# A change to a kernel

A Trainium2 kernel in Tile. Each change is traced through the code before it is run; then its result is given, and at the end why.

## The inputs

From the reference program:

~~~python
kernel_name = 'mk_gnn_resnorm_d1_gnn_r8_5393a1'
~~~

The reference program's inputs, by name, type and shape:

~~~text
x: float32 [6250, 128]
src: int32 [206250]
dst: int32 [206250]
edge_attr_32: float32 [206250, 32]
edge_attr_32_n2: float32 [206250, 32]
edge_weight: float32 [206250]
L0_gnn_rad_W1: float32 [32, 128]
L0_gnn_rad_b1: float32 [128]
L0_gnn_rad_W2: float32 [128, 128]
L0_gnn_rad_b2: float32 [128]
L0_gnn_sph_W1: float32 [32, 128]
L0_gnn_sph_b1: float32 [128]
L0_gnn_sph_W2: float32 [128, 128]
L0_gnn_sph_b2: float32 [128]
L0_gnn_Wq: float32 [128, 128]
L0_gnn_Wk: float32 [128, 128]
L0_gnn_Wv: float32 [128, 128]
~~~

## The kernel

This version passes the check below.

~~~python
import math
from contextlib import ExitStack
import numpy as np
import concourse.bass as bass
import concourse.tile as tile
from concourse import mybir
from concourse.bass import ds
from concourse.masks import make_identity
from concourse._compat import with_exitstack
F32 = mybir.dt.float32
BF16 = mybir.dt.bfloat16
U8 = mybir.dt.uint8
I32 = mybir.dt.int32
AF = mybir.ActivationFunctionType
OP = mybir.AluOpType
AX = mybir.AxisListType
PSUM = bass.MemoryType.PSUM
DRAM = bass.MemoryType.DRAM
SP = mybir.EngineType.SP
WAIT = mybir.DependencyInfo(mybir.DependencyClass.Sync, mybir.DependencyReason.DATA)
P = 128
N = 6250
D = 128
HEADS = 8
HD = D // HEADS
R = 32
E = 206250
GT = 16
QT = 4
NQ = GT // QT
NG = math.ceil(E / (P * GT))
NT = NG * GT
EG = P * GT
EQ = P * QT
QUADS = math.ceil(E / EQ)
NB = math.ceil(N / P)
NBC = 7
ROWS = (NB + 1) * P
W = 32
LB = 4
U = 6
XU = 6
MSGS = 7
RING = 10
CHECK = 20
XL = 3
NEIGHBORS = 16.0
EPS = 1e-5
SCALE = 1.0 / (math.sqrt(HD) * NEIGHBORS)
@with_exitstack
def gnn_kernel(ctx, tc, x, src, dst, weight, edges, rad_W1, rad_b1, rad_W2, rad_b2,
               sph_W1, sph_b1, sph_W2, sph_b2, Wq, Wk, Wv, out):
    nc = tc.nc
    const = ctx.enter_context(tc.tile_pool(name="const", bufs=1))
    dram = ctx.enter_context(tc.tile_pool(name="dram", bufs=1, space=DRAM))
    kv_tab = dram.tile([NB * P, 2 * D], F32, name="kv_tab")
    rel_lin = dram.tile([NT, P], BF16, name="rel_lin")
    acc = dram.tile([ROWS, D], F32, name="acc")
    wkv = const.tile([P, 2 * D], F32, name="wkv")
    wq = const.tile([P, D], F32, name="wq")
    dst_i = const.tile([P, NT], I32, name="dst_i")
    src_i = const.tile([P, NT], I32, name="src_i")
    src_x = const.tile([P, math.ceil(XU * U / GT) * GT], I32, name="src_x")
    scale = const.tile([P, NT], F32, name="scale")
    w1 = const.tile([P, D], F32, name="w1")
    w2 = const.tile([P, 2, D], F32, name="w2")
    b1 = const.tile([P, 2], F32, name="b1")
    b2 = const.tile([P, 2], F32, name="b2")
    bsum = const.tile([P, 1], F32, name="bsum")
    brow = const.tile([3, QT, D], BF16, name="brow")
    onesb = const.tile([3, P], BF16, name="onesb")
    ident = const.tile([P, P], F32, name="ident")
    col = const.tile([P, P], F32, name="col")
    row = const.tile([P, 1], F32, name="row")
    roww = const.tile([P, 1], F32, name="roww")
    ones = const.tile([P, P], F32, name="ones")
    eps = const.tile([P, 1], F32, name="eps")
    rel = const.tile([P, NT], F32, name="rel")
    gb_i = const.tile([1, NG], I32, name="gb_i")
    off = const.tile([P, NG, NQ], F32, name="off")
    rowq = const.tile([P, NG], F32, name="rowq")
    rowp = const.tile([P, NG], F32, name="rowp")
    gb = const.tile([P, NG], F32, name="gb")
    step = const.tile([P, NG - 1], F32, name="step")
    ends = const.tile([P, 8], F32, name="ends")
    general = const.tile([1, 1], I32, name="general")
    gp = ctx.enter_context(tc.tile_pool(name="group", bufs=2))
    ep = ctx.enter_context(tc.tile_pool(name="edge", bufs=2))
    aux = ctx.enter_context(tc.tile_pool(name="aux", bufs=1, space=PSUM))
    side = aux.tile([P, QT * P], F32, name="side")
    colp, rowwp = side[:, :P], side[:, P:P + 1]
    alphas = side[:, 2 * P:2 * P + U * HEADS].rearrange("p (t h) -> p t h", h=HEADS)
    def unit_of(name, bufs, width=D):
        return ep.tile([P, U, width], F32, name=name, bufs=bufs)
    def gather(o, table, index):
        return nc.gpsimd.indirect_dma_start(
            out=o, out_offset=None, in_=table,
            in_offset=bass.IndirectOffsetOnAxis(ap=index, axis=0))
    turn_of_quads = ((0, 0), (0, 1), (0, 2), (1, 0), (0, 3), (1, 2), (1, 1), (2, 0), (1, 3), (2, 1), (2, 2), (2, 3))
    order = [(b + g) * NQ + j for b in range(0, NG, 3) for g, j in turn_of_quads if (b + g) * NQ + j < QUADS]
    order[-7:] = [*range((NG - 2) * NQ, (NG - 1) * NQ), QUADS - 1, QUADS - 3, QUADS - 2]
    units = []
    for a, *rest in (order[i:i + 3] for i in range(0, len(order), 3)):
        units.append([a * QT + t for t in range(QT)])
        if rest:
            b, c = rest
            units[-1] += [b * QT, b * QT + 1]
            units.append([c * QT + t for t in range(QT)] + [b * QT + 2, b * QT + 3])
    UNITS = len(units)
    layers = [[(unit[0] // QT, 0), (unit[0] // QT, 1)] for unit in units]
    for v in range(1, UNITS, 2):
        b = units[v][-1] // QT
        layers[max(v - 2, 0)].append((b, 0))
        layers[v - 1].append((b, 1))
    group_of = [[t // GT for t in unit] for unit in units]
    first = [min(v for v in range(UNITS) if g in group_of[v]) for g in range(NG)]
    last = [max(v for v in range(UNITS) if g in group_of[v]) for g in range(NG)]
    place_of = {t: (v, k) for v, unit in enumerate(units) for k, t in enumerate(unit)}
    r_of = {}
    feats_of, relb_of, act_of, kv_of, hot_of, hotT_of, x_of, q_of, msg_of = ({} for _ in range(9))
    po_of, part_of, to_of, tot_of, xT_of, y0_of, kq_of, pick_of, pq_of, pw_of = ({} for _ in range(10))
    def tiles_in(ps, v):
        return ps.rearrange("p (t d) -> p t d", d=D)[:, :len(units[v])]
    def gathers(v, mark=None):
        kv = unit_of("kv", RING, 2 * D)
        for k, t in enumerate(units[v]):
            o = gather(kv[:, k, :], kv_tab, src_i[:, t:t + 1])
            if mark is not None and k == 0:
                tc.add_manual_dep(o.ins, mark.ins.name, WAIT, reason="no gather ahead of TensorE")
        kv_of[v] = kv
    def load_feats(g):
        feats_of[g] = gp.tile([P, EG // 2], F32, name="feats", bufs=3)
        nc.sync.dma_start(feats_of[g], edges[g])
    def quads_in(g):
        return min(NQ, QUADS - g * NQ)
    def load_rel(g):
        relb_of[g] = gp.tile([P, EQ], BF16, name="relb")
        r = rel_lin[g * GT:(g + 1) * GT, :].rearrange("(j t) e -> j (t e)", j=NQ)
        nc.sync.dma_start(relb_of[g], r[:, None, :].to_broadcast([NQ, W, EQ]))
    def pick(g):
        n = quads_in(g)
        pick_of[g] = gp.tile([P, NQ, W], F32, name="pick")
        nc.vector.tensor_tensor(
            pick_of[g][:, :n, :], colp[:, None, :W].to_broadcast([P, n, W]),
            off[:, g, :n, None].to_broadcast([P, n, W]), op=OP.is_equal)
    def turn_q(g, pt):
        n = quads_in(g)
        o = nc.tensor.matmul(pt[:, :n * W], x_of[g], pick_of[g][:, :n, :], start=True, stop=True)
        xT_of[g] = gp.tile([P, P], F32, name="xT")
        return o, lambda: nc.vector.tensor_copy(xT_of[g][:, :n * W], pt[:, :n * W])
    def make_q(g, pt):
        n = quads_in(g) * W
        o = nc.tensor.matmul(pt[:n, :D], xT_of[g][:, :n], wq, start=True, stop=True)
        q_of[g] = gp.tile([P, D], F32, name="q")
        return o, lambda: nc.vector.tensor_copy(q_of[g][:n, :], pt[:n, :D])
    def one_hots_T(g):
        hotT_of[g] = gp.tile([P, EQ], F32, name="hotT")
        nc.vector.tensor_tensor(hotT_of[g], relb_of[g], rowwp.to_broadcast([P, EQ]),
                                op=OP.is_equal)
    def rows_from(table, at):
        return table.bitcast(U8).rearrange("n b -> (n b)")[ds(at, P * D * 4)].rearrange(
            "(p b) -> p b", p=P)
    def load_x(g):
        r_of[g] = nc.values_load(gb_i[:1, g:g + 1], engines=(SP,), min_val=0, max_val=(N - P) * D * 4,
                                 skip_runtime_bounds_check_because="the table is clamped to it")
        x_of[g] = gp.tile([P, D], F32, name="x", bufs=XL + 4)
        nc.sync.dma_start(x_of[g].bitcast(U8), rows_from(x, r_of[g]))
    manual = ctx.enter_context(ExitStack())
    manual.enter_context(tc.manual_schedule())
    nc.sync.dma_start(src_x, src[:, :math.ceil(XU * U / GT) * GT])
    nc.scalar.dma_start(wkv[:, :D], Wk)
    nc.scalar.dma_start(wkv[:, D:], Wv)
    nc.scalar.dma_start(wq, Wq)
    make_identity(nc, ident)
    nc.gpsimd.iota(col, pattern=[[1, P]], base=0, channel_multiplier=0,
                   allow_small_or_imprecise_dtypes=True)
    nc.gpsimd.iota(row, pattern=[[1, 1]], base=0, channel_multiplier=1,
                   allow_small_or_imprecise_dtypes=True)
    nc.vector.memset(ones, 1.0)
    nc.vector.memset(eps, EPS)
    lit = const.tile([P, 1], F32, name="lit")
    nc.scalar.activation(lit, eps, AF.Silu)
    nc.vector.memset(ends, 0.0)
    nc.vector.memset(onesb, 1.0)
    with tc.tile_pool(name="nodes", bufs=1) as nodes, \
            tc.tile_pool(name="nodes_ps", bufs=2, space=PSUM) as nps:
        chunks = [(c, min(QT, NB - c)) for c in range(0, NB, QT)]
        xs_of = {}
        smalls = []
        for i, (w, b, bb) in enumerate(((rad_W2, rad_b1, rad_b2), (sph_W2, sph_b1, sph_b2))):
            smalls += [(w2[:, i, :], w), (b1[:, i:i + 1], b[:, None]), (b2[:, i:i + 1], bb[:, None])]
        for i, w in enumerate((rad_W1, sph_W1, rad_W1, sph_W1)):
            smalls.append((w1[i * R:(i + 1) * R, :], w))
        def load_nodes(k):
            c, n = chunks[k]
            xs = ep.tile([P, EQ], F32, name=("act", "act_b")[k % 2], bufs=4).rearrange("p (t d) -> p t d", d=D)
            xs_of[k, "nodes"] = xs
            full = min(n, N // P - c)
            if full > 0:
                nc.sync.dma_start(xs[:, :full, :],
                                  x[c * P:(c + full) * P, :].rearrange("(p n) d -> p n d", p=P))
            if full < n:
                nc.vector.memset(xs[:, full, :], 0.0)
                nc.sync.dma_start(xs[:N - (c + full) * P, full, :], x[(c + full) * P:, :])
        def gather_x(v):
            xs_of[v, "x"] = xs = unit_of("msg", MSGS)
            for k, t in enumerate(units[v]):
                gather(xs[:, k, :], x, src_x[:, t:t + 1])
        def turn(k, a, n):
            pt = nps.tile([P, QT, P], F32, name="pt", bufs=3)
            for i in range(n):
                nc.tensor.transpose(pt[:, i, :], xs_of[k][:, a + i, :], ident)
            xT_of[k, a] = nodes.tile([P, QT, P], F32, name="xT", bufs=4)
            nc.scalar.activation(xT_of[k, a][:, :n, :], pt[:, :n, :], AF.Copy)
        def k_and_v(k, a, n):
            if a == 0:
                kv_of[k] = unit_of("kv", RING, 2 * D)
            for h in range(0, n, 2):
                m = min(2, n - h)
                pk = nps.tile([P, 2, 2 * D], F32, name="pk", bufs=3)
                for i in range(m):
                    nc.tensor.matmul(pk[:, i, :], xT_of[k, a][:, h + i, :], wkv, start=True, stop=True)
                nc.vector.tensor_copy(kv_of[k][:, a + h:a + h + m, :], pk[:, :m, :])
            return kv_of[k]
        def store(k, kvs):
            c, n = chunks[k]
            nc.sync.dma_start(kv_tab[c * P:(c + n) * P, :].rearrange("(p n) d -> p n d", p=P),
                              kvs[:, :n, :])
        weights = nodes.tile([P, NT], F32, name="weights")
        qb = nodes.tile([P, NG, NQ], F32, name="qb")
        relT = nodes.tile([P, math.ceil(NT / P), P], BF16, name="relT")
        df = nodes.tile([1, NG * NQ], F32, name="df")
        b_in = nodes.tile([3, 2, D], F32, name="b_in")
        b_left = nodes.tile([3, D], F32, name="b_left")
        b_part = nodes.tile([3, D], BF16, name="b_part")
        b_all = nodes.tile([3, D], F32, name="b_all")
        b_row = nodes.tile([3, 3], F32, name="b_row")
        for i, b in enumerate((rad_b2, sph_b2)):
            smalls.append((b_in[:, i, :], b[None, :].to_broadcast([3, D])))
        def bias_rows():
            nc.vector.tensor_tensor(b_left, b_in[:, 0, :], b_in[:, 1, :], op=OP.add)
            for i in range(3):
                nc.vector.tensor_copy(b_part, b_left)
                nc.vector.tensor_scalar(b_row[:, i:i + 1], row[:3], float(i), None, op0=OP.is_equal)
                if i == 0:
                    nc.vector.tensor_scalar(b_all, b_part, b_row[:, 0:1], None, op0=OP.mult)
                else:
                    nc.vector.scalar_tensor_tensor(b_all, b_part, b_row[:, i:i + 1], b_all,
                                                   op0=OP.mult, op1=OP.add)
                if i < 2:
                    nc.vector.tensor_tensor(b_left, b_left, b_part, op=OP.subtract)
            nc.vector.tensor_copy(brow, b_all[:, None, :].to_broadcast([3, QT, D]))
        def firsts():
            nc.vector.tensor_copy(df, dst_i[:1, ::QT])
        def starts():
            pq = nps.tile([P, NG * NQ], F32, name="pb", bufs=1)
            nc.tensor.matmul(pq, ones[:1, :], df, start=True, stop=True)
            nc.vector.tensor_scalar(qb.rearrange("p g j -> p (g j)"), pq, float(N - W), 0.0,
                                    op0=OP.min, op1=OP.max)
        def receivers(part):
            g = slice(part * NG // 4, (part + 1) * NG // 4)
            t = slice(g.start * GT, g.stop * GT)
            relv = rel[:, t].rearrange("p (g j t) -> p g j t", j=NQ, t=QT)
            nc.vector.tensor_copy(rel[:, t], dst_i[:, t])
            nc.vector.tensor_tensor(
                relv, relv, qb[:, g, :, None].to_broadcast([P, g.stop - g.start, NQ, QT]),
                op=OP.subtract)
        def tables():
            nc.vector.tensor_scalar(gb, qb[:, :, 0], float(N - P), None, op0=OP.min)
            nc.vector.tensor_scalar(gb_i, gb[:1], float(D * 4), None, op0=OP.mult)
            load_x(0)
            for j in range(NQ):
                b = slice(j * W, (j + 1) * W)
                nc.vector.tensor_scalar(roww[b, :], row[b, :], float(j * W), None, op0=OP.subtract)
                nc.vector.tensor_tensor(rowq[b], qb[b, :, j], gb[b], op=OP.subtract)
            nc.vector.tensor_scalar(rowq, rowq, roww, None, op0=OP.add)
            nc.vector.tensor_tensor(off, gb[:, :, None].to_broadcast([P, NG, NQ]), qb, op=OP.subtract)
            nc.vector.tensor_scalar(off, off, row, None, op0=OP.add)
            nc.vector.tensor_copy(rowwp, roww)
            nc.vector.tensor_copy(colp, col)
        def steps():
            nc.vector.tensor_tensor(step, gb[:, 1:], gb[:, :NG - 1], op=OP.subtract)
            nc.vector.tensor_scalar(rowp[:, 1:], step, -1.0, row, op0=OP.mult, op1=OP.add)
            nc.vector.memset(rowp[:, :1], -1.0)
        def turn_rel(t):
            n = min(P, NT - t)
            pt = nps.tile([P, QT, P], F32, name="pt", bufs=3)
            nc.tensor.transpose(pt[:n, 0, :], rel[:, t:t + n], ident)
            nc.scalar.activation(relT[:n, t // P, :], pt[:n, 0, :], AF.Copy)
        def store_rel(a, b):
            for i, n in ((slice(a, min(b, NT // P)), P), (slice(NT // P, b), NT % P)):
                if i.start < i.stop:
                    t = slice(i.start * P, i.start * P + (i.stop - i.start) * n)
                    nc.sync.dma_start(rel_lin[t, :].rearrange("(n p) e -> p n e", p=n), relT[:n, i, :])
        def first_rel():
            turn_rel(0)
            store_rel(0, 1)
        AHEAD = RING - 2
        beside = {3: [firsts], 4: [starts], 5: [lambda: receivers(0)], 6: [tables],
                  7: [first_rel], 11: [steps]}
        q0 = []
        def first_q(f):
            q0.append(nps.tile([P, NG * NQ], F32, name="pb", bufs=1)[:, :D])
            f(0, q0[-1])[1]()
        n = len(chunks)
        beside.update({n + 1: [lambda: pick(0)], n + 2: [lambda: first_q(turn_q)],
                       n + 3: [lambda: one_hots_T(0)], n + 4: [lambda: first_q(make_q)], n + 5: [bias_rows]})
        for part in range(1, 4):
            beside.setdefault(7 + part, []).append(lambda part=part: receivers(part))
        for v in range(XU):
            gather_x(v)
        warm = nps.tile([P, NG * NQ], F32, name="pb", bufs=1)
        for _ in range(12):
            nc.tensor.transpose(warm[:, :P], ident, ident)
        for k in range(8):
            load_nodes(k)
            if k == 5:
                nc.sync.dma_start(dst_i, dst)
        work = [((k, "nodes"), 0, n) for k, (c, n) in enumerate(chunks)]
        for v in range(XU):
            work += [((v, "x"), a, min(QT, U - a)) for a in range(0, U, QT)]
        turn(*work[0])
        turn(*work[1])
        for i, (k, a, n) in enumerate(work):
            if i + 2 < len(work):
                turn(*work[i + 2])
            kvs = k_and_v(k, a, n)
            for o, w in smalls[i:i + 1]:
                nc.scalar.dma_start(o, w)
            if i >= len(chunks):
                kv_of[k[0]] = kvs
                t = (i - len(chunks) + 1) * P
                if t < NT:
                    turn_rel(t)
                for f in beside.get(i, []):
                    f()
                continue
            store(i, kvs)
            if i + 8 < len(chunks):
                load_nodes(i + 8)
            if i == 4:
                nc.sync.dma_start(src_i, src)
            for f in beside.get(i, []):
                f()
            if i == len(chunks) - 1:
                load_rel(0)
                load_feats(0)
                nc.sync.dma_start(weights, weight)
        for v in range(XU, AHEAD):
            gathers(v)
        nc.vector.tensor_tensor(bsum, b2[:, 0:1], b2[:, 1:2], op=OP.add)
        store_rel(1, math.ceil(NT / P))
        full = UNITS // 8 * 8
        for v in list(range(8)) + list(range(full, UNITS)):
            for k in range(0, len(units[v]), QT):
                m = min(QT, len(units[v]) - k)
                i, t = v * U + k, units[v][k]
                o, w = scale[:, i:i + m], weights[:, t:t + m]
                if v < 8:
                    o, w = (a[:, :full * U].rearrange("p (c t) -> p c t", t=8 * U)[:, :, b:b + m]
                            for a, b in ((scale, i), (weights, t)))
                nc.vector.tensor_scalar(o, w, SCALE, None, op0=OP.mult)
    with tc.tile_pool(name="ps", bufs=1, space=PSUM) as pp:
        def one_hots(g):
            hot_of[g] = gp.tile([P, GT, W], F32, name="hot", bufs=3)
            nc.vector.tensor_tensor(
                hot_of[g], rel[:, g * GT:(g + 1) * GT, None].to_broadcast([P, GT, W]),
                colp[:, None, :W].to_broadcast([P, GT, W]), op=OP.is_equal)
        readers = {}
        def after(o, mark, reason):
            tc.add_manual_dep(o.ins, mark.ins.name, WAIT, reason=reason)
        def behind(o, *banks):
            for bank in banks:
                if bank in readers:
                    after(o, readers.pop(bank), "a bank has one user at a time")
        def hidden_of(ph, k, q, i):
            g, j = divmod(q, NQ)
            r, c = 2 * R * (j // 2) + i * R, EQ * (j % 2)
            o = nc.tensor.matmul(ph[:, k, :], w1[r:r + R, :], feats_of[g][r:r + R, c:c + EQ],
                                 start=True, stop=True)
            behind(o, "ph%d" % k)
        def q_at_edges(v, part):
            for k in part:
                t = units[v][k]
                g, j = divmod(t // QT, NQ)
                b = slice(j * W, (j + 1) * W)
                o = nc.tensor.matmul(tiles_in(pq_of[v], v)[:, k], hotT_of[g][b, t % QT * P:(t % QT + 1) * P],
                                     q_of[g][b, :], start=True, stop=True)
                behind(o, "pq%d" % (k // QT))
        def hidden(s, v=None):
            ph = pp.tile([P, 3, EQ], F32, name="ph", bufs=1)
            for k, (q, i) in enumerate(layers[s][:3]):
                if v is not None and k == 2:
                    q_at_edges(v, range(QT))
                hidden_of(ph, k, q, i)
            if v is not None:
                q_at_edges(v, range(len(layers[s][:3]) // 3 * QT, len(units[v])))
            return ph
        def silu(ps, k, q, i):
            act = ep.tile([P, EQ], F32, name="act" if k < 2 else "act_b", bufs=4)
            readers["ph%d" % k] = nc.scalar.activation(act, ps[:, k, :], AF.Silu, bias=b1[:, i:i + 1])
            act_of[q, i] = act
        def silus(s, ph):
            for k, (q, i) in enumerate(layers[s][:3]):
                silu(ph, k, q, i)
        def weigh(v):
            n = len(units[v])
            for k in range(0, n, QT):
                m = min(QT, n - k) * D
                o = nc.tensor.matmul(pw_of[v][:, k * D:k * D + m], onesb,
                                     brow.rearrange("p t d -> p (t d)")[:, :m], start=True, stop=False)
                behind(o, "pw%d" % (k // QT))
            for k, t in enumerate(units[v]):
                for i in range(2):
                    o = nc.tensor.matmul(tiles_in(pw_of[v], v)[:, k],
                                         act_of[t // QT, i][:, t % QT * P:(t % QT + 1) * P], w2[:, i, :],
                                         start=False, stop=(i == 1 and k in (QT - 1, n - 1)))
            return o
        def multiply(v):
            kq_of[v] = unit_of("kq", 2)
            n = len(units[v])
            o = nc.vector.tensor_tensor(kq_of[v][:, :n], tiles_in(pq_of[v], v), kv_of[v][:, :n, :D],
                                        op=OP.mult)
            readers["pq0"] = readers["pq1"] = o
        def weigh_scores(v):
            m = kq_of[v][:, :len(units[v])]
            o = nc.vector.tensor_tensor(m, tiles_in(pw_of[v], v), m, op=OP.mult)
            readers["pw0"] = readers["pw1"] = o
        def scores(v):
            n = len(units[v])
            alpha = alphas[:, :n, :]
            nc.vector.tensor_reduce(alpha, kq_of[v][:, :n].rearrange("p t (h e) -> p t h e", e=HD),
                                    AX.X, OP.add)
            nc.vector.tensor_tensor(alpha, alpha,
                                    scale[:, v * U:v * U + n, None].to_broadcast([P, n, HEADS]), op=OP.mult)
            return alpha
        def messages(v, alpha):
            n = len(units[v])
            msg_of[v] = unit_of("msg", MSGS)
            nc.vector.tensor_tensor(
                msg_of[v][:, :n].rearrange("p t (h e) -> p t h e", e=HD),
                kv_of[v][:, :n, D:].rearrange("p t (h e) -> p t h e", e=HD),
                alpha[:, :, :, None].to_broadcast([P, n, HEADS, HD]), op=OP.mult)
        def message(t):
            v, k = place_of[t]
            return msg_of[v][:, k, :]
        def sum_quads(g, po, bank):
            for t in range(QT):
                for j in range(NQ):
                    o = nc.tensor.matmul(po[j * W:(j + 1) * W, :], hot_of[g][:, j * QT + t, :],
                                         message(g * GT + j * QT + t), start=(t == 0), stop=(t == QT - 1))
                    behind(o, bank)
            return o
        def wide_one_hots(q):
            t = slice(q * QT, (q + 1) * QT)
            d = gp.tile([P, QT], F32, name="d", bufs=NQ)
            nc.vector.tensor_copy(d, dst_i[:, t])
            nc.vector.tensor_scalar(d, d, gb[:, q // NQ:q // NQ + 1], None, op0=OP.subtract)
            hot_of[q, "wide"] = ep.tile([P, EQ], F32, name="wide", bufs=3).rearrange(
                "p (t r) -> p t r", r=P)
            nc.vector.tensor_tensor(hot_of[q, "wide"], d[:, :, None].to_broadcast([P, QT, P]),
                                    colp[:, None, :].to_broadcast([P, QT, P]), op=OP.is_equal)
        def sum_wide(po, t, start=False, stop=False):
            q = t // QT
            return nc.tensor.matmul(po, hot_of[q, "wide"][:, t % QT, :], message(t),
                                    start=start, stop=stop)
        def place(g):
            to = to_of[g] = gp.tile([P, 2, P], F32, name="to" if g < NG - 1 else "to_end",
                                    bufs=2 if g < NG - 1 else 1)
            if g < NG - 1:
                nc.vector.tensor_scalar(to[:, 0, :], colp, rowq[:, g:g + 1], None, op0=OP.is_equal)
            nc.vector.tensor_scalar(to[:, 1, :], colp, rowp[:, g:g + 1], None, op0=OP.is_equal)
        def part_sums(g, po):
            n = quads_in(g) * W
            part_of[g] = gp.tile([P, D], F32, name="part")
            return nc.vector.tensor_copy(part_of[g][:n, :], po[:n, :])
        def sum_group(g, ph, bank):
            n, part, to = quads_in(g) * W, part_of[g], to_of[g]
            o = nc.tensor.matmul(ph, to[:n, 0, :], part[:n, :], start=True, stop=(g == 0))
            behind(o, bank)
            if g:
                nc.tensor.matmul(ph, to[:, 1, :], tot_of[g - 1], start=False, stop=True)
            tot_of[g] = gp.tile([P, D], F32, name="tot")
        def totals(g, ph):
            nc.vector.tensor_copy(tot_of[g], ph)
            return add_x(g, ph)
        def first_of(g):
            return max(g - (g - (NG - LB)) % LB, 0)
        def add_x(g, total):
            start = first_of(g)
            if g == start:
                y0_of[g] = (gp.tile([P, LB, D], F32, name="y0"), gp.tile([P, LB, 2], F32, name="mv"))
            return nc.vector.tensor_tensor(y0_of[start][0][:, g - start, :], total, x_of[g], op=OP.add)
        def moments(g):
            y0, mv = y0_of[first_of(g)]
            k = g - first_of(g)
            st = gp.tile([P, 6], F32, name="st")
            nc.vector.bn_stats(st, y0[:, k, :])
            nc.vector.bn_aggr(mv[:, k, :], st)
        def roots(a, b):
            start = first_of(a)
            sd = gp.tile([P, LB], F32, name="sd")
            nc.scalar.activation(sd[:, :b - a], y0_of[start][1][:, a - start:b - start, 1], AF.Sqrt,
                                 bias=eps)
            return sd
        def shifts(a, b, sd):
            start, n = first_of(a), b - a
            rs = gp.tile([P, LB], F32, name="rs")
            nc.vector.reciprocal(rs[:, :n], sd[:, :n])
            shift = gp.tile([P, LB], F32, name="shift")
            nc.vector.scalar_tensor_tensor(shift[:, :n], y0_of[start][1][:, a - start:b - start, 0], -1.0,
                                           rs[:, :n], op0=OP.mult, op1=OP.mult)
            return rs, shift
        def apply(a, b, rs, shift):
            for g in range(a, b):
                y = y0_of[first_of(g)][0][:, g - first_of(g), :]
                nc.scalar.activation(y, y, AF.Identity, scale=rs[:, g - a:g - a + 1],
                                     bias=shift[:, g - a:g - a + 1])
                written.append((g, y))
        def normalize(a, b, sd):
            apply(a, b, *shifts(a, b, sd))
        def statistics(g):
            moments(g)
            if g < NG - LB and first_of(g + 1) > g:
                a, b, v, made = first_of(g), g + 1, last[g] + 3, []
                beside.setdefault(v + 1, []).append(lambda: made.append(roots(a, b)))
                at(v + 1, lambda: made.append(shifts(a, b, made[0])))
                beside.setdefault(v + 2, []).append(lambda: apply(a, b, *made[1]))
        def write_rows(n=1):
            for _ in range(min(n, len(written))):
                g, y = written.pop(0)
                nc.sync.dma_start(rows_from(out, r_of.pop(g)), y.bitcast(U8))
        def outside(o, values, low, high):
            lo = gp.tile([values.shape[0], 2], F32, name="lo", bufs=2)
            nc.vector.tensor_reduce(lo[:, 0:1], values, AX.X, OP.min)
            nc.vector.tensor_reduce(lo[:, 1:2], values, AX.X, OP.max)
            nc.vector.tensor_scalar(lo[:, 0:1], lo[:, 0:1], float(low), None, op0=OP.is_lt)
            nc.vector.scalar_tensor_tensor(o, lo[:, 1:2], float(high), lo[:, 0:1],
                                           op0=OP.is_gt, op1=OP.add)
        checks = [lambda: outside(ends[:, 0:1], rel, 0, W - 1),
                  lambda: outside(ends[:, 1:2], rowq, 0, P - 1),
                  lambda: outside(ends[:, 2:3], step, 0, P),
                  lambda: outside(ends[:, 3:4], gb[:, :1], 0, 0),
                  lambda: outside(ends[:, 4:5], gb[:, NG - 1:], N - P, N - P)]
        def verdict(ps):
            pe = ps[:1, U * D:U * D + 8]
            o = nc.tensor.matmul(pe, ones[:, :1], ends, start=True, stop=True)
            behind(o, "pw1")
            def read():
                found = gp.tile([1, 1], F32, name="found")
                o = nc.vector.tensor_reduce(found, pe, AX.X, OP.add)
                nc.vector.tensor_scalar(general, found, 0.0, None, op0=OP.is_gt)
                return o
            return read
        written = []
        G = NG - 1
        tasks, beside = {}, {}
        def at(v, f):
            tasks.setdefault(v, []).append(f)
        turns = {first[g] - 2: g for g in range(1, NG)}
        makes = {first[g] - 1: g for g in range(1, NG)}
        last_slot = [max(s for s in range(UNITS) for q, _ in layers[s] if q // NQ == g) for g in range(NG)]
        sums = {last[g] + 2: g for g in range(G - 1)}
        closes = {last[g] + 3: g for g in range(G - 1)}
        for g in range(NG):
            if first[g] - 4 >= 0:
                at(first[g] - 4, lambda g=g: pick(g))
            if g < G:
                at(first[g] + 2, lambda g=g: one_hots(g))
                at(last[g] + 1 if g < G - 1 else last[g], lambda g=g: place(g))
            if g < G - 1:
                at(last[g] + 3, lambda g=g: statistics(g))
            if g >= XL:
                at(first[g] - 8, lambda g=g: load_x(g))
                at(last_slot[g - 3], lambda g=g: load_feats(g))
            if g >= 2:
                at(max(first[g - 2] - 1, 0), lambda g=g: load_rel(g))
        for i, f in enumerate(checks):
            at(first[CHECK] + 2 * i, f)
        judged = next(v for v in range(first[CHECK] + 2 * len(checks) + 1, UNITS)
                      if v not in sums and v not in closes)
        for i in range(3):
            at(first[G - 2] + i, lambda q=G * NQ + (0, 2, 1)[i]: wide_one_hots(q))
        at(first[G - 1], lambda: place(G))
        pick(1)
        ph = hidden(0)
        for g in range(1, 3):
            load_feats(g)
            load_x(g)
        load_rel(1)
        silus(0, ph)
        for q, i in layers[0][3:]:
            hidden_of(ph, 2, q, i)
            silu(ph, 2, q, i)
        mark = None
        for v in range(UNITS - 2):
            pq_of[v] = pp.tile([P, 2 * EQ], F32, name="pq", bufs=1)
            after_q, after_w = [], []
            for k, (at_v, f) in enumerate(((turns, turn_q), (makes, make_q))):
                if v in at_v:
                    o, copy = f(at_v[v], pq_of[v][:, (U + k) * D:(U + k + 1) * D])
                    behind(o, "pq1")
                    after_q.append(copy)
            ph = hidden(v + 1, v)
            pw_of[v] = pp.tile([P, 2 * EQ], F32, name="pw", bufs=1)
            small = [pw_of[v][:, (U + k) * D:(U + k + 1) * D] for k in range(2)]
            if v in sums:
                g = sums[v]
                sum_quads(g, small[0], "pw1")
                after_w.append(lambda g=g: part_sums(g, small[0]))
            if v in closes:
                g = closes[v]
                sum_group(g, small[1], "pw1")
                after_w.append(lambda g=g: totals(g, small[1]))
            if v == judged:
                after_w.append(verdict(pw_of[v]))
            past, mark = mark, weigh(v)
            silus(v + 1, ph)
            for f in beside.get(v, []):
                f()
            if v + AHEAD < UNITS:
                gathers(v + AHEAD, past)
            multiply(v)
            for f in after_q:
                readers["pq1"] = f()
            if v in makes:
                one_hots_T(makes[v])
            weigh_scores(v)
            for f in after_w:
                readers["pw1"] = f()
            messages(v, scores(v))
            for f in tasks.get(v, []):
                f()
            write_rows()
            if v == first[G - 1]:
                n = nc.values_load(general, min_val=0, max_val=1)
        a, b = UNITS - 2, UNITS - 1
        pq_of[a] = pp.tile([P, 2 * EQ], F32, name="pq", bufs=1)
        ph = hidden(b, a)
        pw_of[a] = pp.tile([P, 2 * EQ], F32, name="pw", bufs=1)
        weigh(a)
        silus(b, ph)
        end = pp.tile([P, 3, EQ], F32, name="ph", bufs=1)
        sum_quads(G - 1, end[:, 0, :D], "ph0")
        wide = [t for unit in units for t in unit if t // GT == G]
        po = end[:, 2, :D]
        for t in wide:
            if place_of[t][0] < a:
                o = sum_wide(po, t, start=(t == wide[0]))
                behind(o, "ph2")
        multiply(a)
        part_sums(G - 1, end[:, 0, :D])
        pq_of[b] = pp.tile([P, 2 * EQ], F32, name="pq", bufs=1)
        q_at_edges(b, range(QT))
        sum_group(G - 1, end[:, 1, :D], "ph1")
        weigh_scores(a)
        pw_of[b] = pp.tile([P, 2 * EQ], F32, name="pw", bufs=1)
        weigh(b)
        sd = roots(G - 3, G - 1)
        normalize(G - 3, G - 1, sd)
        write_rows()
        messages(a, scores(a))
        totals(G - 1, end[:, 1, :D])
        moments(G - 1)
        for t in wide:
            if place_of[t][0] == a:
                sum_wide(po, t)
        nc.tensor.matmul(po, to_of[G][:, 1, :], tot_of[G - 1], start=False, stop=False)
        write_rows()
        sd = roots(G - 1, G)
        multiply(b)
        normalize(G - 1, G, sd)
        write_rows()
        weigh_scores(b)
        messages(b, scores(b))
        for t in units[b]:
            sum_wide(po, t, stop=(t == units[b][-1]))
        add_x(G, po)
        moments(G)
        sd = roots(G, G + 1)
        rs = gp.tile([P, LB], F32, name="rs")
        nc.vector.reciprocal(rs[:, 0:1], sd[:, 0:1])
        ys, mv = y0_of[first_of(G)]
        y = ys[:, LB - 1, :]
        nc.vector.tensor_scalar(y, y, mv[:, LB - 1, 0:1], rs[:, 0:1], op0=OP.subtract, op1=OP.mult)
        nc.sync.dma_start(out[N - P:, :], y)
    manual.close()
    def scatter_add(index, values):
        nc.gpsimd.indirect_dma_start(out=acc, out_offset=bass.IndirectOffsetOnAxis(ap=index, axis=0),
                                     in_=values, in_offset=None, compute_op=OP.add)
    def general_group(g):
        with tc.tile_pool(name="lg", bufs=1) as lg, tc.tile_pool(name="lb", bufs=1) as lb, \
                tc.tile_pool(name="lps", bufs=1, space=PSUM) as pp:
            feats = lg.tile([P, EG // 2], F32, name="feats_l")
            nc.sync.dma_start(feats, edges[ds(g, 1)].rearrange("o p e -> (o p) e"))
            cols = ds(g * GT, GT)
            src_g = lg.tile([P, GT], I32, name="src_g")
            nc.vector.tensor_copy(src_g, src_i[:, cols])
            dst_g = lg.tile([P, GT], I32, name="dst_g")
            nc.vector.tensor_copy(dst_g, dst_i[:, cols])
            dstf_g = lg.tile([P, GT], F32, name="dstf_g")
            nc.vector.tensor_copy(dstf_g, dst_g)
            scale_g = lg.tile([P, GT], F32, name="scale_g")
            nc.sync.dma_start(scale_g, weight[:, cols])
            nc.vector.tensor_scalar(scale_g, scale_g, SCALE, None, op0=OP.mult)
            for j in range(NQ):
                kv = lb.tile([P, QT, 2 * D], F32, name="kv_l")
                qe = lb.tile([P, QT, D], F32, name="qe_l")
                xe = lb.tile([P, QT, D], F32, name="xe_l")
                for t in range(j * QT, (j + 1) * QT):
                    gather(kv[:, t % QT, :], kv_tab, src_g[:, t:t + 1])
                    gather(xe[:, t % QT, :], x, dst_g[:, t:t + 1])
                px = pp.tile([P, QT, P], F32, name="px_l")
                for t in range(QT):
                    nc.tensor.transpose(px[:, t, :], xe[:, t, :], ident)
                nc.vector.tensor_copy(xe, px)
                pq = pp.tile([P, QT, D], F32, name="pq_l")
                for t in range(QT):
                    nc.tensor.matmul(pq[:, t, :], xe[:, t, :], wq, start=True, stop=True)
                nc.vector.tensor_copy(qe, pq)
                r0, c0 = 2 * R * (j // 2), EQ * (j % 2)
                act = lb.tile([P, 2, EQ], F32, name="act_l")
                for i in range(2):
                    ph = pp.tile([P, EQ], F32, name="ph_l")
                    r = slice(r0 + i * R, r0 + (i + 1) * R)
                    nc.tensor.matmul(ph, w1[r, :], feats[r, c0:c0 + EQ], start=True, stop=True)
                    nc.scalar.activation(act[:, i, :], ph, AF.Silu, bias=b1[:, i:i + 1])
                pt = pp.tile([P, EQ], F32, name="pt_l")
                for i in range(2):
                    nc.tensor.matmul(pt, w2[:, i, :], act[:, i, :], start=(i == 0), stop=(i == 1))
                wt = act[:, 0, :]
                nc.vector.tensor_scalar(wt, pt, bsum, None, op0=OP.add)
                pw = pp.tile([P, QT, D], F32, name="pw_l")
                for t in range(QT):
                    nc.tensor.transpose(pw[:, t, :], wt[:, t * P:(t + 1) * P], ident)
                m = qe
                nc.vector.tensor_tensor(m, qe, kv[:, :, :D], op=OP.mult)
                nc.vector.tensor_tensor(m, m, pw, op=OP.mult)
                alpha = lb.tile([P, QT, HEADS], F32, name="alpha_l")
                nc.vector.tensor_reduce(alpha, m.rearrange("p t (h e) -> p t h e", e=HD), AX.X, OP.add)
                nc.vector.tensor_tensor(
                    alpha, alpha,
                    scale_g[:, j * QT:(j + 1) * QT, None].to_broadcast([P, QT, HEADS]), op=OP.mult)
                msg = xe
                nc.vector.tensor_tensor(
                    msg.rearrange("p t (h e) -> p t h e", e=HD),
                    kv[:, :, D:].rearrange("p t (h e) -> p t h e", e=HD),
                    alpha[:, :, :, None].to_broadcast([P, QT, HEADS, HD]), op=OP.mult)
                for t in range(QT):
                    d = dstf_g[:, j * QT + t:j * QT + t + 1]
                    pd = pp.tile([P, P], F32, name="pd")
                    nc.tensor.transpose(pd, d.to_broadcast([P, P]), ident)
                    same = lb.tile([P, P], F32, name="same")
                    nc.vector.tensor_scalar(same, pd, d, None, op0=OP.is_equal)
                    earlier = lb.tile([P, P], F32, name="earlier")
                    nc.vector.tensor_tensor(earlier, same, before, op=OP.mult)
                    to = lb.tile([P, 4], F32, name="to")
                    nc.vector.tensor_reduce(to[:, 0:1], earlier, AX.X, OP.max)
                    nc.vector.tensor_tensor(to[:, 1:2], spare, d, op=OP.subtract)
                    nc.vector.tensor_tensor(to[:, 2:3], to[:, 1:2], to[:, 0:1], op=OP.mult)
                    to_i = lb.tile([P, 1], I32, name="to_i")
                    nc.vector.tensor_tensor(to_i, to[:, 2:3], d, op=OP.add)
                    ps = pp.tile([P, D], F32, name="ps_l")
                    nc.tensor.matmul(ps, same, msg[:, t, :], start=True, stop=True)
                    part = lb.tile([P, D], F32, name="part_l")
                    nc.scalar.activation(part, ps, AF.Copy)
                    scatter_add(to_i, part)
    def general_rows(r):
        with tc.tile_pool(name="ln", bufs=1) as lp:
            a = lp.tile([P, D], F32, name="a")
            nc.sync.dma_start(a, acc[ds(r, P), :])
            st = lp.tile([P, 6], F32, name="st_l")
            nc.vector.bn_stats(st, a)
            mv = lp.tile([P, 2], F32, name="mv_l")
            nc.vector.bn_aggr(mv, st)
            sd = lp.tile([P, 1], F32, name="sd_l")
            nc.scalar.activation(sd, mv[:, 1:2], AF.Sqrt, bias=eps)
            rs = lp.tile([P, 1], F32, name="rs_l")
            nc.vector.reciprocal(rs, sd)
            y = lp.tile([P, D], F32, name="y_l")
            nc.vector.tensor_scalar(y, a, mv[:, 0:1], rs, op0=OP.subtract, op1=OP.mult)
            nc.sync.dma_start(out[ds(r, P), :], y)
    with tc.If(n == 0, preferred_fallthrough_block=False) as held:
        pass
    with held.Else():
        before = const.tile([P, P], F32, name="before")
        nc.vector.tensor_scalar(before, col, row, None, op0=OP.is_lt)
        spare = const.tile([P, 1], F32, name="spare")
        nc.vector.tensor_scalar(spare, row, float(NB * P), None, op0=OP.add)
        nc.sync.dma_start(acc[:N, :], x)
        with tc.For_i(0, NG, 1) as g:
            general_group(g)
        with tc.For_i(0, N - P, P) as r:
            general_rows(r)
        general_rows(N - P)
_WEIGHTS = ["rad_W1", "rad_b1", "rad_W2", "rad_b2", "sph_W1", "sph_b1", "sph_W2", "sph_b2",
            "Wq", "Wk", "Wv"]
def _columns(v, mode):
    return np.pad(np.asarray(v), (0, NT * P - E), mode=mode).reshape(NT, P).T
def _features(*both):
    halves = [np.pad(np.asarray(v), ((0, NT * P - E), (0, 0))).reshape(NG, 2, EG // 2, R)
              for v in both]
    return np.stack(halves, axis=2).transpose(0, 1, 2, 4, 3).reshape(NG, P, EG // 2)
def kernel(**inputs):
    import concourse.bacc as bacc
    from concourse.bass_utils import run_bass_kernel_spmd
    given = {
        "x": inputs["x"],
        "src": _columns(inputs["src"], "edge"),
        "dst": _columns(inputs["dst"], "edge"),
        "weight": _columns(inputs["edge_weight"], "constant"),
        "edges": _features(inputs["edge_attr_32"], inputs["edge_attr_32_n2"]),
        **{w: inputs["L0_gnn_" + w] for w in _WEIGHTS},
    }
    nc = bacc.Bacc("TRN2", target_bir_lowering=False, num_devices=1)
    arrays, args = {}, []
    for name, v in given.items():
        v = np.ascontiguousarray(v)
        arrays[f"in_{name}"] = v
        args.append(nc.dram_tensor(f"in_{name}", v.shape, mybir.dt.from_np(v.dtype),
                                   kind="ExternalInput").ap())
    out = nc.dram_tensor("out_0", (N, D), F32, kind="ExternalOutput").ap()
    with tile.TileContext(nc) as tc:
        gnn_kernel(tc, *args, out)
    return run_bass_kernel_spmd(nc, [arrays], core_ids=[0]).results[0]["out_0"]
~~~

## The check

Each version is built for the chip and then run in the instruction-level simulator with its race detector on. The run must end, and the outputs must be finite and agree with the reference within bounds. A version can fail by a data race, a semaphore race, a deadlock, NaN or inf, wrong values, a read of memory that it has not written, or a refusal by the build. The simulator fills memory that was never written with NaN and refuses most reads of bytes that still belong to an earlier tile. Tile gives a tile its slot at its first write; tiles of one tag take their slots in the order in which the code first writes them, while other ready work may be reordered; a deadlock over slots is found when the kernel is built.

## Change 1, to the kernel above

~~~diff
--- before.py
+++ after.py
@@ -42,6 +42,11 @@
 XU = 6
 MSGS = 7
 RING = 10
+ROW_BYTES = 2 * D * 4
+ROW_TILES = 26
+ROW_FIRST = 14
+ROW_LEAD = 5
+ROW_UNIT = 32
 CHECK = 20
 XL = 3
 NEIGHBORS = 16.0
@@ -61,6 +66,7 @@
     dst_i = const.tile([P, NT], I32, name="dst_i")
     src_i = const.tile([P, NT], I32, name="src_i")
     src_x = const.tile([P, math.ceil(XU * U / GT) * GT], I32, name="src_x")
+    at_i = const.tile([ROW_TILES, P], I32, name="at_i")
     scale = const.tile([P, NT], F32, name="scale")
     w1 = const.tile([P, D], F32, name="w1")
     w2 = const.tile([P, 2, D], F32, name="w2")
@@ -116,18 +122,41 @@
     first = [min(v for v in range(UNITS) if g in group_of[v]) for g in range(NG)]
     last = [max(v for v in range(UNITS) if g in group_of[v]) for g in range(NG)]
     place_of = {t: (v, k) for v, unit in enumerate(units) for k, t in enumerate(unit)}
-    r_of = {}
+    row_at = [ROW_FIRST + (n + 1) * (UNITS - 4 - ROW_FIRST) // ROW_TILES for n in range(ROW_TILES)]
+    r_of, row_of = {}, {}
     feats_of, relb_of, act_of, kv_of, hot_of, hotT_of, x_of, q_of, msg_of = ({} for _ in range(9))
     po_of, part_of, to_of, tot_of, xT_of, y0_of, kq_of, pick_of, pq_of, pw_of = ({} for _ in range(10))
     def tiles_in(ps, v):
         return ps.rearrange("p (t d) -> p t d", d=D)[:, :len(units[v])]
     def gathers(v, mark=None):
         kv = unit_of("kv", RING, 2 * D)
-        for k, t in enumerate(units[v]):
+        for k, t in enumerate(units[v][:U - 1] if v in row_at else units[v]):
             o = gather(kv[:, k, :], kv_tab, src_i[:, t:t + 1])
             if mark is not None and k == 0:
                 tc.add_manual_dep(o.ins, mark.ins.name, WAIT, reason="no gather ahead of TensorE")
         kv_of[v] = kv
+    def load_rows(v):
+        n = next((n for n in range(ROW_TILES) if v <= row_at[n] - ROW_LEAD), None)
+        start = (row_at[n - 1] if n else ROW_FIRST) - ROW_LEAD + 1 if n is not None else UNITS
+        if v < start:
+            return
+        slots, pieces = row_at[n] - ROW_LEAD + 1 - start, P // ROW_UNIT
+        a, b = ((j * pieces + slots - 1) // slots for j in (v - start, v - start + 1))
+        if v == start:
+            row_of[row_at[n]] = ep.tile([P, EQ], F32, name="wide", bufs=3)[:, None, :2 * D]
+        table = kv_tab.bitcast(U8).rearrange("(o n) b -> o (n b)", o=1)
+        for e in range(a * ROW_UNIT, min(b, pieces) * ROW_UNIT, ROW_UNIT):
+            _, rows = nc.values_load_multi_w_load_instructions(
+                at_i[n:n + 1, e:e + ROW_UNIT], engines=(SP,), min_val=0,
+                max_val=(N - 1) * ROW_BYTES, skip_runtime_bounds_check_because="senders are nodes")
+            for p in range(ROW_UNIT):
+                nc.sync.dma_start(row_of[row_at[n]][e + p:e + p + 1, 0, :].bitcast(U8),
+                                  table[:, ds(rows[p], ROW_BYTES)])
+    def kv_parts(v):
+        n = len(units[v])
+        if v not in row_at:
+            return [(slice(0, n), kv_of[v][:, :n])]
+        return [(slice(0, n - 1), kv_of[v][:, :n - 1]), (slice(n - 1, n), row_of[v])]
     def load_feats(g):
         feats_of[g] = gp.tile([P, EG // 2], F32, name="feats", bufs=3)
         nc.sync.dma_start(feats_of[g], edges[g])
@@ -229,7 +258,7 @@
         weights = nodes.tile([P, NT], F32, name="weights")
         qb = nodes.tile([P, NG, NQ], F32, name="qb")
         relT = nodes.tile([P, math.ceil(NT / P), P], BF16, name="relT")
-        df = nodes.tile([1, NG * NQ], F32, name="df")
+        df = scale[:1, :NG * NQ]
         b_in = nodes.tile([3, 2, D], F32, name="b_in")
         b_left = nodes.tile([3, D], F32, name="b_left")
         b_part = nodes.tile([3, D], BF16, name="b_part")
@@ -348,6 +377,14 @@
                 nc.sync.dma_start(weights, weight)
         for v in range(XU, AHEAD):
             gathers(v)
+        rows_f = nodes.tile([P, ROW_TILES], F32, name="rows_f")
+        for k, v in enumerate(row_at):
+            c = units[v][-1]
+            nc.vector.tensor_scalar(rows_f[:, k:k + 1], src_i[:, c:c + 1],
+                                    float(ROW_BYTES), None, op0=OP.mult)
+        pt = nps.tile([P, QT, P], F32, name="pt", bufs=3)
+        nc.tensor.transpose(pt[:ROW_TILES, 0, :], rows_f, ident)
+        nc.vector.tensor_copy(at_i, pt[:ROW_TILES, 0, :])
         nc.vector.tensor_tensor(bsum, b2[:, 0:1], b2[:, 1:2], op=OP.add)
         store_rel(1, math.ceil(NT / P))
         full = UNITS // 8 * 8
@@ -419,8 +456,9 @@
         def multiply(v):
             kq_of[v] = unit_of("kq", 2)
             n = len(units[v])
-            o = nc.vector.tensor_tensor(kq_of[v][:, :n], tiles_in(pq_of[v], v), kv_of[v][:, :n, :D],
-                                        op=OP.mult)
+            for u, kv in kv_parts(v):
+                o = nc.vector.tensor_tensor(kq_of[v][:, u], tiles_in(pq_of[v], v)[:, u], kv[:, :, :D],
+                                            op=OP.mult)
             readers["pq0"] = readers["pq1"] = o
         def weigh_scores(v):
             m = kq_of[v][:, :len(units[v])]
@@ -435,12 +473,12 @@
                                     scale[:, v * U:v * U + n, None].to_broadcast([P, n, HEADS]), op=OP.mult)
             return alpha
         def messages(v, alpha):
-            n = len(units[v])
             msg_of[v] = unit_of("msg", MSGS)
-            nc.vector.tensor_tensor(
-                msg_of[v][:, :n].rearrange("p t (h e) -> p t h e", e=HD),
-                kv_of[v][:, :n, D:].rearrange("p t (h e) -> p t h e", e=HD),
-                alpha[:, :, :, None].to_broadcast([P, n, HEADS, HD]), op=OP.mult)
+            for u, kv in kv_parts(v):
+                nc.vector.tensor_tensor(
+                    msg_of[v][:, u].rearrange("p t (h e) -> p t h e", e=HD),
+                    kv[:, :, D:].rearrange("p t (h e) -> p t h e", e=HD),
+                    alpha[:, u, :, None].to_broadcast([P, u.stop - u.start, HEADS, HD]), op=OP.mult)
         def message(t):
             v, k = place_of[t]
             return msg_of[v][:, k, :]
@@ -632,6 +670,7 @@
             for f in tasks.get(v, []):
                 f()
             write_rows()
+            load_rows(v)
             if v == first[G - 1]:
                 n = nc.values_load(general, min_val=0, max_val=1)
         a, b = UNITS - 2, UNITS - 1
~~~

### Trace

1. Hunks in order.
 - Constants: ROW_BYTES=1024, ROW_TILES=26, ROW_FIRST=14, ROW_LEAD=5, ROW_UNIT=32.
 - `at_i`, a const tile [26,128] I32.
 - `row_at`, `row_of`; `gathers` skips the sixth tile of units in `row_at`.
 - `load_rows`: tiles of ep tag "wide" (bufs=3), SP register loads, 128 one-row DMAs per row tile. `kv_parts` splits the reads.
 - `df` becomes `scale[:1, :NG * NQ]`.
 - `rows_f`, a transpose into a "pt" PSUM tile, a copy to `at_i`.
 - `multiply` and `messages` loop over `kv_parts`.
 - The main loop calls `load_rows(v)` after `write_rows()`.

2. Sizes. NG=ceil(206250/2048)=101, NT=1616, QUADS=ceil(206250/512)=403. `order` has 403 entries, so 134 full triples and one single quad give UNITS=2*134+1=269. Every unit has 6 tiles except unit 268, which has 4. `row_at[n]` = 14+(n+1)*251//26: 23, 33, 42, ..., 245 (n=23), 255 (n=24), 265 (n=25). All are below 267, so all are handled inside `for v in range(UNITS - 2)`, and each such unit has 6 tiles. Skipping with `[:U - 1]` leaves kv column 5 unwritten; `kv_parts` reads columns 0..4 from kv and the last from `row_of`. Does anyone else read column 5? Only `multiply` and `messages` read `kv_of` here, both through `kv_parts`. Closed. The first gather of a unit in the loop carries v+8, and the smallest row unit is 23, so the prologue's gathers are untouched.

3. Pieces of `load_rows`. For n=0 start is 14-5+1=10 and slots=23-5+1-10=9, pieces=4. v=10 gives a=(0+8)//9=0, b=(4+8)//9=1, so piece 0. v=18 gives a=(32+8)//9=4, b=(36+8)//9=4, nothing; the four pieces have all been issued earlier (v=10,12,14,16). For n=25 start is 255-4=251, slots=261-251=10: v=251 gives a=9//10=0, b=13//10=1; v=260 ends at b=(40+9)//10=4. All 128 rows are written before unit 265 reads. For v above 260, n is None, start=269 and the function returns. Coverage closes.

4. Addresses. The row is `table[:, ds(rows[p], ROW_BYTES)]` with `kv_tab` viewed as bytes, 1024 per row; destination is [1,256] F32 as [1,1024] bytes. The largest address is 6249*1024=6,398,976, below 2^24, so the fp32 path through VectorE is exact. Partition p of column c holds the sender of edge p in tile c; the transpose puts it at `at_i[k, p]`, and the load uses `at_i[n, e+p]` for partition e+p. `c = units[v][-1]` is the same tile as position n-1. Values agree.

5. `rows_f` and its transpose. `src_i` is loaded at i==4, before it is read. The 26 loop trips write all 26 columns of `rows_f`; the transpose reads [P,26] and writes 26 partitions by 128, and the copy reads exactly that into `at_i`. The "pt" tag has bufs=3 and its earlier users have readers issued. PSUM to VectorE to an I32 SBUF output is a legal route. Closed.

6. `df` in `scale`. `firsts` writes `scale[:1, :404]`, `starts` reads it in a matmul at i==4, and the later scale writes are WAR against that matmul. Tile tracks both as accesses of the same tile. Its values are later replaced: for v<8 the strided writes cover columns 0..263*6 in step, and the tail loop covers 264..268. Each column `scores` reads is overwritten. Closed.

7. Space. `at_i` adds 512 bytes per partition, `rows_f` 104 before padding, and `df` gives back 1616. Tag "wide" already existed with three 2 KiB slots. No growth worth a sum. Whether 32 live SP registers fit beside the `r_of` ones depends on builder lines that are not printed; it is left open.

8. DRAM order: `kv_tab` stores precede the row DMAs in code, and Tile puts semaphores between them. VectorE's `in0` from PSUM and `in1` from SBUF in the split multiply is one PSUM input each. `readers` keeps the last of the two multiplies; VectorE is strict FIFO as the Trainium skill (TensorE page) states, so the last one covers the first. Closed.

9. Slots of tag "wide". Is the count of three enough for two kinds of user? Row tiles alone: the tile for `row_at[n]` is first written at row_at[n-1]-4 and last read at row_at[n]; two are live at once, e.g. rows 255 and 265 at v=251..255. Three slots suffice through v=255. After `messages(255)` only the tile of unit 265 is live.

10. The other user is `wide_one_hots`, called as `at(first[G - 2] + i, ...)` for i=0,1,2, with G=100. first[98]: the block for base 96 occupies order indices 384..395, and quad 392 (98,0) is at index 391. The triple at 390..392 is 389, 392, 391, triple number 130, so unit 260 holds quad 389 and two tiles of 392. first[98]=260. The one-hots for quads 400, 402, 401 are written at v=260, 261, 262, before any use.

11. Their last reads: the final seven entries are 396,397,398,399,402,400,401. Triple 399,402,400 makes units 266 and 267; 401 is unit 268. All reads are by `sum_wide` after the loop, beyond v=266. So all three one-hot tiles hold their slots from v=260..262 to the tail, which already fills bufs=3 on its own.

12. Add the row tile of unit 265, written from v=251 and last read by `messages(265, ...)` at v=265. At v=260 slots: row 265 plus quad 400. At v=261: row 265, 400, 402. At v=262 the tile for quad 401 needs a fourth slot. It must wait for the release of row 265.

13. Can that release come first? `nc.vector.tensor_tensor(hot_of[q, "wide"], ...)` is issued on VectorE in the tasks of v=262; the reads that free row 265 are VectorE instructions of `multiply(265)` and `messages(265)`, three units later. `manual.enter_context(tc.manual_schedule())` holds the order of the code, and VectorE is strict FIFO. The one-hot waits for an instruction behind it on its own queue. Nor can the earlier one-hots be freed: `sum_wide` uses are later still. The cycle has no way out on any schedule that keeps the code's order.

14. Weighing. Addresses, coverage, the alias with `scale` and the split reads hold. The certain fault is four live tiles in the three slots of tag "wide" at v=262, a slot wait that can never be met; the build finds it. The only rival is a refusal over SP registers, which the printed lines do not show. The forecast is a deadlock.

Verdict before the run: it deadlocks (chance of passing: 4 in 100).

### Result

The version deadlocked.

~~~text
DeadlockException: Deadlock detected!
Tile wide_31502 (needed by I-31503, InstTensorTensor from kernel.py::499) is waiting for a slot of tag 'wide' (without tag= or offset=, a tile's tag is its name) of pool 'edge' (bufs=3); all of that tag's slots are held by wide_30302, wide_31376, wide_31440.
If the tiles on a line above must be live at the same time, raise bufs= for their tag or give some of them another tag.
  line 862, in kernel: with tile.TileContext(nc) as tc:
~~~

## Trying a fix

Steps 11 to 13 found this fault: likely wide_30302 is unit 265's row tile, wide_31376 and wide_31440 the one-hots of quads 400 and 402, and wide_31502 that of 401 at v=262. The last row unit must be read by then; a fourth buffer would cost 2 KiB.

~~~diff
--- before.py
+++ after.py
@@ -123,5 +123,5 @@
     last = [max(v for v in range(UNITS) if g in group_of[v]) for g in range(NG)]
     place_of = {t: (v, k) for v, unit in enumerate(units) for k, t in enumerate(unit)}
-    row_at = [ROW_FIRST + (n + 1) * (UNITS - 4 - ROW_FIRST) // ROW_TILES for n in range(ROW_TILES)]
+    row_at = [ROW_FIRST + (n + 1) * (first[NG - 3] + 2 - ROW_FIRST) // ROW_TILES for n in range(ROW_TILES)]
     r_of, row_of = {}, {}
     feats_of, relb_of, act_of, kv_of, hot_of, hotT_of, x_of, q_of, msg_of = ({} for _ in range(9))
~~~

The span becomes 248, so `row_at` runs from 23 to 262 in gaps of 9 or 10, still enough for four pieces each. `messages(262)` reads the last row tile before the tasks of v=262 write the third one-hot, so at most three tiles are live. All 26 units keep six tiles, and no space is added. The remaining risk is a fault hidden by the deadlock, above all the 32 SP registers per piece and the aliased `df`. Chance of passing: 77 in 100.

The patched version passed the check.

The run confirms that ending the row units at 262 clears the deadlock with no fault hidden behind it; the patched version was not run on a chip. The patch cures the fault and keeps all 26 row tiles. The last row unit moves from 265 to 262, and the mean gap between row units falls from 9.68 to 9.56. The try's "must be read by then" is too strong: the one-hot of quad 401 could be written later instead.

## Why change 1 failed

The deciding rule is that a tile takes its slot at its first write and keeps it until its last use. The check's description gives the first half, and the message shows the second: three earlier tiles still hold all the slots.

Before the change only the three one-hots of `wide_one_hots` used tag `wide` of pool `edge`, so they could hold all three slots until `sum_wide` reads them after the loop. The change adds the row tile of unit 265, which is still to be read at v=262, so the one-hot of quad 401 needs a fourth slot there. The patch changes only `row_at`, which bears out the try's reading of the tile names.

On a chip. The build stops while the instructions are being ordered, so no program exists and nothing reaches a chip.

The trace in hindsight. The trace foresaw the deadlock, and steps 9 to 13 decided it. One number is loose where it should be exact: step 6's "columns 0..263*6" ends at 1578, but `full`=264 and `[:, :full * U]` reaches columns 0..1583. The conclusion that every column read is overwritten stands.

Step 7 left the 32 SP registers open on builder lines that are not printed. The patched version keeps the same `load_rows`, `kv_parts` and `df` alias, so the register count, the row addresses, the `scale` alias and the split reads pass the check there.

To carry over. When a change borrows an existing tag for a second kind of tile, list the units in which each kind is live, including the last trips where the first kind already fills `bufs`, and count the slots at each first write.
